# A change to a kernel

A Trainium2 kernel in raw Bass. Each change is traced through the code before it is run; then its result is given, and at the end why.

## The inputs

From the reference program:

~~~python
kernel_name = 'mk_conv_attn_hybrid_d4_conv_nhwc96_r4_de6c17'
~~~

The reference program's inputs, by name, type and shape:

~~~text
x: float32 [32, 56, 56, 24]
L0_conv_ln1_g: float32 [24]
L0_conv_ln1_b: float32 [24]
L0_conv_wq: float32 [24, 24]
L0_conv_wk: float32 [24, 24]
L0_conv_wv: float32 [24, 24]
L0_conv_wo: float32 [24, 24]
L0_conv_bo: float32 [24]
L0_conv_w1: float32 [24, 96]
L0_conv_b1: float32 [96]
L0_conv_w2: float32 [96, 24]
L0_conv_b2: float32 [24]
L0_conv_ln2_g: float32 [24]
L0_conv_ln2_b: float32 [24]
L1_conv_ln_w: float32 [24]
L1_conv_ln_b: float32 [24]
L1_conv_w_in: float32 [24, 96]
L1_conv_b_in: float32 [96]
L1_conv_conv_w: float32 [3, 3, 48, 24]
L1_conv_conv_b: float32 [24]
L2_attn_w1: float32 [48, 24]
L2_attn_bn1_gamma: float32 [48]
L2_attn_bn1_beta: float32 [48]
L2_attn_bn1_mean: float32 [48]
L2_attn_bn1_var: float32 [48]
L2_attn_r: float32 [48, 48]
L2_attn_i: float32 [48, 48]
L2_attn_rb: float32 [48]
L2_attn_ib: float32 [48]
L2_attn_w2: float32 [24, 48]
L2_attn_bn2_gamma: float32 [24]
L2_attn_bn2_beta: float32 [24]
L2_attn_bn2_mean: float32 [24]
L2_attn_bn2_var: float32 [24]
L2_ffn_W1: float32 [96, 24]
L2_ffn_b1: float32 [96]
L2_ffn_W2: float32 [24, 96]
L2_ffn_b2: float32 [24]
L3_attn_w1: float32 [48, 24]
L3_attn_bn1_gamma: float32 [48]
L3_attn_bn1_beta: float32 [48]
L3_attn_bn1_mean: float32 [48]
L3_attn_bn1_var: float32 [48]
L3_attn_r: float32 [48, 48]
L3_attn_i: float32 [48, 48]
L3_attn_rb: float32 [48]
L3_attn_ib: float32 [48]
L3_attn_w2: float32 [24, 48]
L3_attn_bn2_gamma: float32 [24]
L3_attn_bn2_beta: float32 [24]
L3_attn_bn2_mean: float32 [24]
L3_attn_bn2_var: float32 [24]
L3_ffn_W1: float32 [96, 24]
L3_ffn_b1: float32 [96]
L3_ffn_W2: float32 [24, 96]
L3_ffn_b2: float32 [24]
~~~

## The kernel

This version passes the check below. Parts that the changes do not touch are left out, as marked.

~~~python
import numpy as np
from contextlib import ExitStack
import concourse.bass as bass
from concourse import mybir
from concourse.alu_op_type import AluOpType as ALU
F32 = mybir.dt.float32
F16 = mybir.dt.float16
F8 = mybir.dt.float8e5
ACT = mybir.ActivationFunctionType
AX = mybir.AxisListType
B, HW, C = 32, 56, 24
NTOK = HW * HW
QI = 4
NQ = B // QI
RW = 32
WS, SHIFT, NH, DH = 7, 3, 3, 8
L = WS * WS
NW = HW // WS
TW = NW * L
HID = 96
HC = HID // RW
CI = 48
TR = 8
TT = TR * HW
# ... lines 25 to 30 stand in the diff
VW = DH + 1
PADL = 64
STEPS = NW * NW // 2
SIDE = PADL + L
HEADS_OF = [(0, 1), (2, 0), (1, 2)]
PADW = HW + 2
KEEP = [("center", 128), ("variance", 128), ("hmask", 3), ("wo", 128),
        ("bo", 1), ("b2", 1), ("cb", 1), ("f3", 2 * HW)]
NBN = 2 * (QI * CI + 2 * RW + 1)
RAW = [("d1", 128), ("d2", 128), ("wq", 128), ("wk", 128), ("wv", 3 * QI * 2 * VW), ("w1", HC * 128),
# ... lines 41 to 45 left out
       ("f1", 2 * HW), ("R0", PAIR), ("R1", PAIR), ("E0", 8 * PAIR), ("E1", 8 * PAIR)]
def offsets(table):
    at, out = 0, {}
# ... lines 49 to 65 left out
    at = GROUP_AT[g] + CR[g] * c
# ... lines 67 to 114 left out
def user_before(bank, k):
    same = [j for j in range(0 if k >= 0 else -NW, k) if bank(j) == bank(k)]
    return same[-1] if same else None
MLP_ORDER = [0, NW - 1] + list(range(1, NW - 1))
def rows_needed(i):
    rows = {(h - SHIFT) % HW // WS for h in range(TR * i, TR * i + TR)}
    return max(MLP_ORDER.index(w) for w in rows) + 1
def score_bank(k):
    return 2 if k < AHEAD and k % 2 else 0
def query_bank(u):
    return 6 if u else 5
def key_bank(u):
# ... lines 127 to 148 stand in the diff
    return n - scalar_fills(n)
FILLS = 2 * LAYER_STEPS
SC_FILLS, VE_FILLS = scalar_fills(FILLS), vector_fills(FILLS)
CHUNK = 6
def build_kernel(nc, x, keep, raw, g2, g4, out, nq=NQ):
    ctx = ExitStack()
    with ctx:
        def sb(name, shape, dt=F32):
            return ctx.enter_context(nc.sbuf_tensor(name, shape, dt))
# ... lines 158 to 170 stand in the diff
        sq = sb("sq", [128, 2, TT])
        lv = sb("lv", [128, 2, TT])
        rs = sb("rs", [128, 2, TT])
        wq = sb("wq", [128, 128])
        wk = sb("wk", [128, 128])
        wv = sb("wv", [128, 2, 2 * C])
        ident = sb("ident", [128, 128])
        spread = sb("spread", [128, 128])
        w1 = sb("w1", [128, HID])
        w2 = sb("w2", [HID, RW])
        wconv = sb("wconv", [128, 9, RW])
        mix1 = sb("mix1", [128, 2, QI * CI])
        mix2 = sb("mix2", [YR, 2, 2 * RW])
        ffn1 = sb("ffn1", [128, 2, HC, 128], F8)
        ffn2 = sb("ffn2", [128, 2, HC, 128], F8)
# ... lines 186 to 194 stand in the diff
        def K(name):
            at, n = KEEP_AT[name]
            return keep_sb[:, at:at + n]
        def R(name):
            at, n = RAW_AT[name]
            return area_h[:, at:at + n]
        xhc = xh[:, :].rearrange("p (w h) -> p w h", h=64)
        def part(area, at, *shape):
            n = int(np.prod(shape))
            v = area[:, at:at + n]
# ... lines 205 to 209 left out
        at = 0
        km, at = part(area_h, at, 2, NW, NH * L)
        qk, at = part(area_h, NTOK, 5, NW, PADL)
# ... lines 213 to 219 stand in the diff
        osb, at = part(area_y, 0, 2, TW)
        osn, at = part(area_y, at, 2, TW)
        lns, at = part(area_y, at, TW)
        rec, at = part(area_y, at, TW)
        assert at <= NTOK
        ring = area_z.rearrange("p (b u n) -> p b u n", b=2, n=NH * PADL)
        def value_blocks(b, jj):
            base = ring[64 * jj:64 * jj + L, b, :, 32 * jj:32 * jj + 1]
            return bass.AP(base.tensor, base.offset,
                           [*base.ap[0:1], [NH * PADL, 2 * NW], [PADL + DH, NH], [1, DH]])
        hid, _ = part(area_y, 0, 4, 2, TW)
        pad = area_t[:, 0:PADW * PADW].rearrange("p (h w) -> p h w", w=PADW)
        yc, at = [None, None], 0
        for g in range(GROUPS):
            yc[g], at = part(area_y, at, QI, CW[g])
# ... lines 235 to 246 stand in the diff
        at += HC * TT
        r16 = area_t[:, at:at + HC * TT // 2].bitcast(F16).rearrange("p (m n) -> p m n", m=HC)
        at += HC * TT // 2
        hq8 = area_t[:, at:at + HC * TT // 2].bitcast(F8).rearrange("p (b m n) -> p b m n", b=2, m=HC)
        at += HC * TT // 2
        o16 = area_t[:, at:at + TT].bitcast(F16).rearrange("p (b n) -> p b n", b=2)
        at += TT
        p16 = area_t[:, at:at + TT // 2].bitcast(F16)
        assert at + TT // 2 <= HW * PAIR
        loaded, tables_loaded = sem("weights_loaded"), sem("transform_tables_loaded")
        x_loaded, w2_loaded = sem("x_loaded"), sem("down_weights_loaded")
        stored = sem("quad_stored")
        su_pe, su_ve, su_sc = sem("setup_product"), sem("setup_vector"), sem("setup_root")
        centered, squared, var_made, logged, root, normed = (
            sem("centered"), sem("squared"), sem("variance_made"), sem("variance_logged"),
            sem("inverse_deviation"), sem("tile_normed"))
        q_made, k_made, v_made = sem("q_made"), sem("k_made"), sem("v_made")
        q_kept, k_kept, v_kept = sem("q_kept"), sem("k_kept"), sem("v_kept")
        q_masked, k_masked = sem("q_masked_by_head"), sem("k_masked_by_head")
        scored, maxed = sem("scores_made"), sem("row_max")
        max_turned, max_kept, max_rows = sem("max_turned"), sem("turned_max_kept"), sem("max_rows_written")
        cross, exped, weighed = sem("turned_scores_made"), sem("probs_ready"), sem("values_weighed")
# ... lines 269 to 275 stand in the diff
            sem("border_zeroed"), sem("conv_made"), sem("conv_negative_exp"), sem("conv_log"),
            sem("conv_sigmoid"), sem("silu_done"), sem("silu_at_its_image"), sem("conv_added"))
        terms_loaded, table_made, table_stored = (
# ... lines 279 to 284 stand in the diff
        f_up, f_half, f_relu, f_hid, f_down, f_out, f_bias, ffn_added = (
            sem("ffn_up"), sem("ffn_up_half"), sem("ffn_relu"), sem("ffn_hidden"), sem("ffn_down"),
            sem("ffn_down_half"), sem("ffn_biased"), sem("ffn_added"))
        passed_pe, passed_ve, passed_gp = sem("pe_passed"), sem("vector_passed"), sem("gpsimd_passed")
# ... lines 289 to 291 left out
        def _(sp):
            sp.dma_start(keep_sb[:, :], keep).then_inc(loaded, 16)
            sp.dma_start(area_h[:, 0:RAW_LOADED], raw[:, 0:RAW_LOADED]).then_inc(loaded, 16)
            sp.sem_inc(stored, 1)
            def load(q):
                sp.dma_start(xw[:, :], x[bass.ds(q, 1), :, :].rearrange("a p n -> (a p) n")
                             ).then_inc(x_loaded, 16)
            def store(q):
                for a, b in ((0, NT - 1), (NT - 1, NT)):
                    sp.wait_ge(ffn_added, q * 2 * NT + NT + b)
                    for j in range(QI):
                        sp.dma_start(out[bass.ds(q, 1), C * j:C * j + C, TT * a:TT * b].rearrange("a p n -> (a p) n"),
                                     xs[RW * j:RW * j + C, TT * a:TT * b]).then_inc(stored, 16)
            load(0)
            at = RAW_AT["m28"][0]
            sp.dma_start(m29[1:128, :], raw[0:127, at:at + QI * CI]).then_inc(m29_loaded, 16)
            sp.dma_start(m29[0:1, :], raw[127:128, at:at + QI * CI]).then_inc(m29_loaded, 16)
            at = RAW_AT["mix2_0"][0]
            for to, n, frm in ((0, CI, 0), (CI, 64 - CI, PAIR), (64, CI, CI)):
                sp.dma_start(down[to:to + n, :, :],
                             raw[frm:frm + n, at:at + 4 * RW].rearrange("p (l n) -> p l n", l=2)
                             ).then_inc(down_loaded, 16)
            for to, n, frm in ((0, HW, 0), (HW + 1, 64 - HW - 1, HW + 1), (64, HW, 0)):
                for u in range(2):
                    a, b = HW * u + frm, HW * u + frm + n
                    at = RAW_AT["f1"][0]
                    sp.dma_start(turns[to:to + n, u, :], raw[a:b, at:at + 2 * HW]).then_inc(terms_loaded, 16)
                    for l in range(2):
                        at = RAW_AT[f"R{l}"][0]
                        sp.dma_start(terms[to:to + n, l, u, :], raw[a:b, at:at + CI]).then_inc(terms_loaded, 16)
            for to in (HW, 64 + HW):
                for u in range(2):
                    sp.dma_start(turns[to:to + 1, u, :], g2[HW + u:HW + u + 1, 0, :]).then_inc(terms_loaded, 16)
                    for l in range(2):
                        at = RAW_AT[f"E{l}"][0] + PAIR * u
                        sp.dma_start(terms[to:to + 1, l, u, :], raw[0:1, at:at + CI]).then_inc(terms_loaded, 16)
            at = RAW_AT["w2"][0]
            for m in range(HC):
                sp.dma_start(w2[RW * m:RW * m + RW, :], raw[0:RW, at + 128 * m:at + 128 * m + RW]
# ... lines 331 to 341 stand in the diff
            def write_max_rows(q):
                for t in range(NW):
                    sp.wait_ge(max_kept, q * NW + t + 1)
                    sp.wait_ge(q_masked, q * NW + t + 1)
                    for j in range(QI):
                        g, jj = j // 2, j % 2
                        sp.dma_start(
                            qm[RW * j + 28:RW * j + 29, t % 3, :, :].rearrange("p w (h n) -> p (w h) n", n=L),
                            mxt[NW * NH * g:NW * NH * g + NW * NH, t % 2, PADL * jj:PADL * jj + L]
                        ).then_inc(max_rows, 16)
            def tables(q, between):
                if q == 0:
                    sp.wait_ge(max_rows, NW * 64)
                    load_transforms()
                sp.wait_ge(attended, q * NW + NW)
                sp.wait_ge(table_stored, 2 * CI // CHUNK * 16)
# ... lines 358 to 364 stand in the diff
                tables(q, lambda: load(q + 1))
                store(q)
            write_max_rows(nq - 1)
            tables(nq - 1, lambda: sp.sem_inc(x_loaded, 16))
            store(nq - 1)
            sp.wait_ge(stored, 1 + 32 * QI * nq)
# ... lines 371 to 378 stand in the diff
                    r = slice(64 * jj, 64 * jj + L)
                    for h, c in ((0, 24), (1, 25), (2, 26), (0, 27)):
                        o = PADL * h + RW * jj + c
# ... lines 382 to 387 stand in the diff
            gp.affine_select(ident[:, :], area_y[:, 0:128], [[-1, 128]], ALU.is_equal, 0.0,
                             base=0, channel_multiplier=1)
            gp.affine_select(spread[:, :].rearrange("p (j h d) -> p j h d", j=QI, h=RW // DH),
                             area_y[:, 0:128].rearrange("p (j h d) -> p j h d", j=QI, h=RW // DH),
                             [[-RW, QI], [-1, RW // DH], [0, DH]], ALU.is_equal, 0.0,
# ... lines 393 to 401 stand in the diff
                if n >= 1:
                    gp.wait_ge(table_stored, 16 * n)
                for u in range(2):
                    gp.tensor_tensor(
                        piece[:, u, :, :], terms[:, l, u, c0:c0 + CHUNK].unsqueeze(2).broadcast_to(whole),
                        turns[:, u, :].unsqueeze(1).broadcast_to(whole), ALU.mult).then_inc(table_made, 1)
                gp.wait_ge(table_made, 3 * n + 2)
                gp.tensor_tensor(piece[:, 0, :, :], piece[:, 0, :, :], piece[:, 1, :, :], ALU.add
                                 ).then_inc(table_made, 1)
                gp.wait_ge(table_made, 3 * n + 3)
                gp.dma_start(f1_all[l, :, 2 * HW * c0:2 * HW * (c0 + CHUNK)].rearrange("p (s n) -> p s n", n=2 * HW),
                             piece[:, 0, :, :]).then_inc(table_stored, 16)
            def input_pads():
# ... lines 415 to 426 stand in the diff
                gp.memset(pad[:, 0:1, :], 0.0)
                gp.memset(pad[:, HW + 1:HW + 2, :], 0.0)
                gp.memset(pad[:, 1:HW + 1, 0:1], 0.0)
# ... lines 430 to 433 left out
                for n_row, i in enumerate(MLP_ORDER):
                    gp.wait_ge(mlp_added, q * NW + n_row + 1)
                    gp.sem_inc(passed_gp, 1)
                    top = WS - SHIFT
                    rows = ((0, WS, WS * i + SHIFT),) if i < NW - 1 else (
# ... lines 439 to 441 left out
                    for a0, a1, h in rows:
                        for w0, we, b0, b1, c in cols:
                            n = (we - w0) * (b1 - b0)
                            ins = gp.tensor_copy(
                                ov[:, h:h + a1 - a0, c:c + n].rearrange("p h (w b) -> p h w b", b=b1 - b0),
# ... lines 447 to 463 stand in the diff
                at = h1[0:121, 0:1, 4 * j:4 * j + 1]
# ... lines 465 to 483 stand in the diff
            act.activation(R("var"), R("var"), ACT.Sqrt).then_inc(su_sc, 1)
            def square(q, which, i):
                k = LN_AT[which, i]
# ... lines 487 to 593 left out
            def mixer(q, l):
                for st in range(ST_FFN):
                    for j in range(ST_STEPS[st]):
                        n = step_of(l, st, j)
                        if on_scalar(n):
                            act.wait_ge(filled, q * FILLS + n + 1)
                            dst, src = mixer_move(st, j, n)
                            act.activation(dst, src, ACT.Relu if st in (ST_H, ST_F2) else ACT.Copy
                                           ).then_inc(sc_kept, 1)
            def ffn(q, l):
                for s in range(FFN_SLOTS):
# ... lines 605 to 617 left out
                    if 0 <= s - 1 < NT:
                        k = l * NT + s - 1
                        for m in range(HC):
# ... lines 621 to 623 left out
                            act.activation(a16[:, (s - 1) % 2, m, :], ps[:, 4 + m, 0:TT], ACT.Copy
# ... lines 625 to 633 left out
            for q in range(nq):
                window_attention(q)
                mlp(q)
                conv(q)
                for l in range(2):
                    mixer(q, l)
# ... lines 640 to 646 stand in the diff
                ve.wait_ge(su_ve, n_su[0])
            ve.wait_ge(loaded, 32)
            su(ve.tensor_scalar(R("var"), R("var"), EPS, None, ALU.add))
            ve.wait_ge(su_sc, 1)
            su(ve.reciprocal(R("var"), R("var")))
            su(ve.tensor_tensor(R("gamma"), R("gamma"), R("var"), ALU.mult))
            su(ve.tensor_tensor(R("mean"), R("mean"), R("gamma"), ALU.mult))
            su(ve.tensor_tensor(R("beta"), R("beta"), R("mean"), ALU.subtract))
            ve.wait_ge(down_loaded, 48)
            for l in range(2):
                a, b = l * QI * CI, (l + 1) * QI * CI
                su(ve.tensor_tensor(R("mean")[:, a:b], R("m28"), R("beta")[:, a:b], ALU.mult))
                su(ve.tensor_tensor(R("var")[:, a:b], R(f"mix1_{l}"), R("gamma")[:, a:b], ALU.mult))
                su(ve.tensor_tensor(mix1[:, l, :], R("var")[:, a:b], R("mean")[:, a:b], ALU.add))
                a = 2 * QI * CI + l * 2 * RW
                su(ve.tensor_tensor(mix2[:, l, :], down[0:YR, l, :],
                                    R("gamma")[0:YR, a:a + 2 * RW], ALU.mult))
# ... lines 664 to 696 left out
            def scale(q, which, i, o, **kw):
# ... lines 698 to 703 left out
                if kw:
                    ve.sem_inc(passed_ve, 1)
                ve.tensor_tensor(o, a, b, ALU.mult, **kw).then_inc(normed, 1)
# ... lines 707 to 713 left out
            def window_attention(q):
                for n in range(-8, STEPS + 5):
                    t, dw = n // 4, n % 4
                    k = n + AHEAD
                    if 0 <= k < STEPS:
# ... lines 719 to 722 left out
                        ve.tensor_reduce(
                            mx[0:SIDE, u % 2, :].rearrange("p (g c r) -> p g c r", g=2, c=4)[:, :, k % 4],
                            ps[0:SIDE, score_bank(k):score_bank(k) + 2, 0:6 * L].rearrange(
                                "p g (r n) -> p g r n", n=L),
                            AX.X, ALU.max).then_inc(maxed, 1)
                    if dw == 0 and 0 <= t - 2 < NW:
                        sl = slice(TW * (t - 2), TW * (t - 1))
                        ve.wait_ge(projected, q * NW + t - 1)
                        ve.scalar_tensor_tensor(xw[:, sl], ps[:, 5, 0:TW], K("bo"), xw[:, sl],
                                                ALU.add, ALU.add).then_inc(attended, 1)
                    if dw == 0 and 0 <= t - 3 < NW:
                        scale_windows(q, LN_WIN2, t - 3)
                    if dw == 1 and t + 2 < NW:
# ... lines 736 to 739 left out
                        ve.tensor_tensor(
                            km[:, u % 2, :, :].rearrange("p w (h n) -> p w h n", n=L),
                            ks[:, u % 3, :, 0:L].unsqueeze(2).broadcast_to([128, NW, NH, L]),
                            K("hmask").unsqueeze(1).unsqueeze(3).broadcast_to([128, NW, NH, L]),
                            ALU.mult).then_inc(k_masked, 1)
                    if dw == 2 and 0 <= t + 1 < NW:
# ... lines 746 to 752 stand in the diff
                            ins = ve.tensor_copy(
                                value_blocks(u % 2, jj),
                                ps[64 * jj:64 * jj + L, 7, 0:NW * 2 * C].rearrange(
                                    "p (u h d) -> p u h d", h=NH, d=DH))
                        ins.then_inc(v_kept, 1)
                    if dw == 3 and t + 2 < NW:
# ... lines 759 to 762 left out
                        ve.tensor_tensor(
                            qm[:, u % 3, :, :].rearrange("p w (h n) -> p w h n", n=L),
                            qs[:, u % 2, :, 0:L].unsqueeze(2).broadcast_to([128, NW, NH, L]),
                            K("hmask").unsqueeze(1).unsqueeze(3).broadcast_to([128, NW, NH, L]),
                            ALU.mult).then_inc(q_masked, 1)
                    if dw == 2 and 0 <= t - 1 < NW:
# ... lines 769 to 771 left out
                        ve.tensor_tensor(osn[:, (t - 1) % 2, :], osb[:, (t - 1) % 2, :], rec, ALU.mult
                                         ).then_inc(out_normed, 1)
            def mlp(q):
                for i in range(NW):
# ... lines 776 to 778 left out
                    ve.scalar_tensor_tensor(xw[:, sl], ps[:, down_bank(i), 0:TW], K("b2"), xw[:, sl],
                                            ALU.add, ALU.add).then_inc(mlp_added, 1)
            def conv(q):
                for i in range(NT):
                    scale_conv(q, i)
                for g in range(GROUPS):
                    for p in range(2):
# ... lines 786 to 788 left out
                        ve.scalar_tensor_tensor(o, ps[:, 4 * g + 2 * p:4 * g + 2 * p + 2, 0:CW[g]], K("cb"), o,
                                                ALU.add, ALU.mult).then_inc(silued, 1)
                    for c in range(CHUNKS):
                        sl = chunk_rows(g, c)
                        ve.wait_ge(conv_moved, (q * GROUPS + g) * CHUNKS + c + 1)
                        ve.tensor_tensor(xs[:, sl], xs[:, sl], ps[:, 4 * g + c, 0:CW[g]], ALU.add
# ... lines 795 to 799 left out
            def mixer(q, l):
                for st in range(ST_FFN):
                    for j in range(ST_STEPS[st]):
# ... lines 803 to 810 stand in the diff
                            ins.then_inc(ve_kept, 1)
            def ffn(q, l):
                o = l * (HC + 1)
                for s in range(FFN_SLOTS):
                    if s < NT:
                        n = step_of(l, ST_FFN, s)
                        ve.wait_ge(filled, q * FILLS + n + 1)
                        sl = slice(TT * s, TT * s + TT)
                        ve.scalar_tensor_tensor(xs[:, sl], ps[:, 7, 0:TT], bn_bias[:, l:l + 1],
                                                xs[:, sl], ALU.add, ALU.add).then_inc(ve_kept, 1)
                    if 0 <= s - 1 < NT:
                        scale(q, LN_FFN(l), s - 1, xq8[:, TT * (s - 1):TT * s], saturate=False)
# ... lines 823 to 826 left out
                    if 0 <= s - 2 < NT:
# ... lines 828 to 831 left out
                        ve.tensor_scalar(p16, o16[:, s % 2, :], fb[:, o + HC:o + HC + 1], None,
                                         ALU.add).then_inc(f_bias, 1)
                        ve.wait_ge(f_bias, q * 2 * NT + k + 1)
                        sl = slice(TT * (s - 2), TT * (s - 1))
                        ve.tensor_tensor(xs[:, sl], xs[:, sl], p16, ALU.add).then_inc(ffn_added, 1)
                    if 0 <= s - 1 < NT:
                        b, k = (s - 1) % 2, l * NT + s - 1
                        for m in range(HC):
# ... lines 840 to 842 left out
                            ve.tensor_scalar(r16[:, m, :], a16[:, b, m, :], fb[:, o + m:o + m + 1],
                                             0.0, ALU.add, ALU.max).then_inc(f_relu, 1)
                        ve.wait_ge(f_relu, (q * 2 * NT + k + 1) * HC)
                        if k >= 2:
                            ve.wait_ge(f_down, q * 2 * NT + k - 1)
                        ve.sem_inc(passed_ve, 1)
# ... lines 849 to 854 stand in the diff
                mlp(q)
                conv(q)
                for l in range(2):
# ... lines 858 to 860 left out
        def _(pe):
            def mm(o, a, b, start=True, stop=True):
                return pe.matmul(o, a, b, start=start, stop=stop)
            pe.wait_ge(loaded, 32)
            mm(ps[:, 0, 0:128], R("d1"), R("wq")).then_inc(su_pe, 1)
            mm(ps[:, 0, 128:256], R("d1"), R("wk")).then_inc(su_pe, 1)
            mm(ps[:, 0, 256:256 + 3 * QI * 2 * VW], R("d1"), R("wv")).then_inc(su_pe, 1)
            mm(ps[:, 1, 0:HC * 128], R("d2"), R("w1")).then_inc(su_pe, 1)
            mm(ps[0:CI, 1, HC * 128:HC * 128 + RW], R("win")[0:RW, :], R("d3")[0:RW, :]).then_inc(su_pe, 1)
            def conv_weights():
                pe.wait_ge(su_ve, N_WIN)
                mm(ps[:, 0, 0:9 * RW], R("d1")[0:CI, :], R("conv")[0:CI, :]).then_inc(su_pe, 1)
            def keep_busy(bank, n):
# ... lines 874 to 892 left out
            def norm(q, which):
# ... lines 894 to 901 left out
                pe.wait_ge(pads_ready, 3)
            def first_keys(q):
                xt = xh[:, 0:TW]
                mm(ps[:, key_bank(0), 0:TW], wk[:, :], xt).then_inc(k_made, 1)
                mm(ps[:, query_bank(0), 0:TW], wq[:, :], xt).then_inc(q_made, 1)
            def window_attention(q):
                def quadrants(bank, still, moving, w, dst):
                    for j in range(QI):
                        g, jj = j // 2, j % 2
                        r = slice(RW * j, RW * j + RW)
                        ins = mm(ps[PADL * jj:PADL * jj + PADL, bank + g, dst:dst + NH * L],
# ... lines 913 to 919 stand in the diff
                    t, dw = n // 4, n % 4
                    k = n + AHEAD
                    if 0 <= k < STEPS:
# ... lines 923 to 930 left out
                        pe.sem_inc(passed_pe, 1)
                        for i in range(2):
                            ins = quadrants(score_bank(k), qs[:, u % 2], km[:, u % 2], 2 * (k % 4) + i, NH * L * i)
                        ins.then_inc(scored, 1)
                    if 0 <= n < STEPS:
# ... lines 936 to 941 left out
                        pe.sem_inc(passed_pe, 1)
# ... lines 943 to 962 left out
                    if dw == 0 and 1 <= t + 2 < NW:
# ... lines 964 to 969 left out
                        mm(ps[:, 7, 0:TW], wk[:, :], xt).then_inc(k_made, 1)
# ... lines 971 to 974 left out
                        mm(ps[:, 6, 0:TW], wq[:, :], xt).then_inc(q_made, 1)
                    if dw == 1 and 0 <= t - 1 < NW:
# ... lines 977 to 979 left out
                        mm(ps[:, 5, 0:TW], spread[:, :], osb[:, (t - 1) % 2, :]).then_inc(sum_spread, 1)
# ... lines 981 to 992 left out
                    if dw == 3 and 0 <= t - 1 < NW:
                        pe.wait_ge(out_normed, q * NW + t)
                        mm(ps[:, 5, 0:TW], K("wo"), osn[:, (t - 1) % 2, :]).then_inc(projected, 1)
# ... lines 996 to 1004 left out
            def mlp(q):
                pe.wait_ge(w2_loaded, 16 * HC)
                for i in range(NW + 1):
                    if i < NW:
# ... lines 1009 to 1014 left out
                        for p in range(2):
# ... lines 1016 to 1018 left out
                            pe.sem_inc(passed_pe, 1)
# ... lines 1020 to 1024 left out
                    if i >= 1:
# ... lines 1026 to 1029 left out
                        pe.sem_inc(passed_pe, 1)
# ... lines 1031 to 1034 left out
            def conv(q):
# ... lines 1036 to 1038 left out
                def tap(g, n):
                    dy, dx = n // 3, n % 3
                    pe.sem_inc(passed_pe, 1)
# ... lines 1042 to 1048 left out
                def move(g):
                    pe.wait_ge(silued, (q * GROUPS + g + 1) * 2)
                    pe.sem_inc(passed_pe, 1)
# ... lines 1052 to 1097 left out
                move(1)
                for i in range(1, NT):
                    variance_mix(i)
                    if i + 2 < NT:
# ... lines 1102 to 1112 stand in the diff
                    pe.wait_ge(ve_kept, q * VE_FILLS + vector_fills(n))
                f3 = K("f3").rearrange("p (r n) -> p r n", r=2)
                keep_busy(5, 2)
                pe.wait_ge(normed, ln_count(q, LN_AT[LN_MIX(l), NT - 1]))
                pe.wait_ge(extra, q * 2 + l + 1)
                for j in range(ST_STEPS[ST_H]):
                    n = step_of(l, ST_H, j)
                    bank_free(n)
                    pe.sem_inc(passed_pe, 1)
                    for i in range(4):
                        w = 4 * j + i
                        for g in range(2):
                            r = slice(64 * g, 64 * g + 64)
                            ins = mm(ps[r, bank_of(n), PAIR * i:PAIR * i + PAIR],
                                     xhc[r, w, :], mix1[r, l, PAIR * g:PAIR * g + PAIR])
# ... lines 1128 to 1187 stand in the diff
                    if s < NT:
                        if s >= 3:
                            pe.wait_ge(f_out, q * 2 * NT + l * NT + s - 2)
                        elif s >= 1:
                            pe.wait_ge(ve_kept, q * VE_FILLS + vector_fills(step_of(l, ST_FFN, s)))
# ... lines 1193 to 1200 stand in the diff
                        pe.wait_ge(f_half, (q + 1) * 2 * NT * HC)
                        first_keys(q + 1)
                    if 0 <= s - 1 < NT:
# ... lines 1204 to 1208 left out
                    if 0 <= s - 2 < NT:
                        i = s - 2
                        k = q * 2 * NT + l * NT + i
                        if s < NT:
                            pe.wait_ge(ve_kept, q * VE_FILLS + vector_fills(step_of(l, ST_FFN, s) + 1))
# ... lines 1214 to 1216 left out
                        pe.sem_inc(passed_pe, 1)
                        for m in range(HC):
                            ins = mm(ps[:, 7, 0:TT], ffn2[:, l, m, :], hq8[:, i % 2, m, :],
                                     start=m == 0, stop=m == HC - 1)
                        ins.then_inc(f_down, 1)
                    if 0 <= s - 1 < NT:
# ... lines 1223 to 1227 left out
                        for m in range(HC):
                            if i >= 1:
                                pe.wait_ge(f_half, (k - 1) * HC + m + 1)
                            pe.sem_inc(passed_pe, 1)
                            mm(ps[:, 4 + m, 0:TT], ffn1[:, l, m, :], xq8[:, TT * i:TT * i + TT]
                               ).then_inc(f_up, 1)
                    if s < NT:
                        pe.wait_ge(ve_kept, q * VE_FILLS + vector_fills(step_of(l, ST_FFN, s) + 1))
# ... lines 1236 to 1257 left out
    at, n = offsets(table)
# ... lines 1259 to 1278 left out
def _constants():
# ... lines 1280 to 1299 left out
    w, k1, k2 = np.ogrid[:HW, :HW, :HW]
    a = 2 * np.pi * (w * (k1 + HW * k2) % NTOK) / NTOK
    g2 = np.zeros((120, HW, 2, HW))
# ... lines 1303 to 1305 left out
    k1, n2, n1 = np.ogrid[:HW, :HW, :HW]
    a = 2 * np.pi * (k1 * (n2 + HW * n1) % NTOK) / NTOK
    g4 = np.zeros((120, HW, HW))
# ... lines 1309 to 1315 left out
def kernel(**inputs):
# ... lines 1317 to 1319 left out
    c, g2, g4 = _constants()
# ... lines 1321 to 1397 left out
~~~

## The check

Each version is built for the chip and then run in the instruction-level simulator with its race detector on. The run must end, and the outputs must be finite and agree with the reference within bounds. A version can fail by a data race, a semaphore race, a deadlock, NaN or inf, wrong values, a read of memory that it has not written, or a refusal by the build. The simulator fills memory that was never written with NaN and refuses most reads of bytes that still belong to an earlier tile.

## Change 1, to the kernel above

~~~diff
--- before.py
+++ after.py
@@ -25,6 +25,7 @@
 NT = HW // TR
 EPS = 1e-5
 BIG = 1e30
+LARGE = 3.4028234e38
 AHEAD = 6
 PAIR = 2 * CI
 YR = 64 + CI
@@ -127,22 +128,34 @@
     return 7 if u else 4
 def down_bank(i):
     return 6 + (i + 1) % 2
-ST_H, ST_F1, ST_F2 = 0, 1, 2
-ST_STEPS = [HW // 4, 2 * CI // 4, 2 * HW // 4, PAIR // 8, HW // 8, PAIR // 8, HW // 8, NT]
-ST_FFN = 7
+ST_H, ST_F1, ST_F2, ST_I1, ST_I2, ST_FFN = range(6)
+FOLDS = 14
+HALF = HW // 2 + 1
+ST_STEPS = [HW // 4, CI // 4, FOLDS + 2, 2 * CI // 8, HW // 4, NT]
 MIX_STEPS = sum(ST_STEPS[:ST_FFN])
 LAYER_STEPS = sum(ST_STEPS)
-def ST_I1(a):
-    return 3 + 2 * a
-def ST_I2(a):
-    return 4 + 2 * a
 def step_of(l, stage, j=0):
     return l * LAYER_STEPS + sum(ST_STEPS[:stage]) + j
+def stage_of(n):
+    n %= LAYER_STEPS
+    for stage, steps in enumerate(ST_STEPS):
+        if n < steps:
+            return stage, n
+        n -= steps
 def bank_of(n):
-    return n % LAYER_STEPS % 8
+    stage, j = stage_of(n)
+    if stage in (ST_F1, ST_F2):
+        return 2 * (j % 4)
+    return j % 8
+def step_before(n):
+    stage, j = stage_of(n)
+    deep = 4 if stage in (ST_F1, ST_F2) else 8
+    return n - deep if j >= deep else None
 def on_scalar(n):
-    n %= LAYER_STEPS
-    return n < MIX_STEPS and n % 2 == 0
+    stage, j = stage_of(n)
+    if stage == ST_F2:
+        return j >= FOLDS
+    return stage != ST_FFN and j % 2 == 0
 def scalar_fills(n):
     return sum(on_scalar(i) for i in range(n))
 def vector_fills(n):
@@ -158,13 +171,14 @@
         def sem(name):
             return ctx.enter_context(nc.semaphore(name))
         keep_sb = sb("keep_sb", [128, KEEP_N])
-        g2_sb = sb("g2_sb", [121, HW, 3 * HW])
+        g2_sb = sb("g2_sb", [120, HALF, 3 * HW])
         turns = sb("turns", [121, 2, 2 * HW])
         terms = sb("terms", [121, 2, 2, CI])
         piece = sb("piece", [121, 2, CHUNK, 2 * HW])
         f1_all = nc.dram_tensor("f1_all", (2, 121, CI * 2 * HW), F32, kind="Internal").ap()
         spike = sb("spike", [128, 1])
-        g4_sb = sb("g4_sb", [120, HW, HW])
+        g4_sb = sb("g4_sb", [122, HW, 2, HW])
+        clip = sb("clip", [112, 2])
         xw = sb("xw", [128, NTOK])
         xs = sb("xs", [128, NTOK])
         act_bias = sb("act_bias", [128, 2])
@@ -186,9 +200,9 @@
         fb8 = sb("fb8", [128, 2 * (HC + 1)], F8)
         fb = sb("fb", [128, 2 * (HC + 1)])
         bn_bias = sb("bn_bias", [128, 2])
-        area_hz = sb("area_hz", [128, 2 * 64 * PAIR])
+        area_hz = sb("area_hz", [128, 2 * NTOK + 64 * PAIR])
         area_ty = sb("area_ty", [128, HW * PAIR + NTOK + HW * 64])
-        area_h, area_z = area_hz[:, 0:64 * PAIR], area_hz[:, 64 * PAIR:]
+        area_h, area_z = area_hz[:, 0:2 * NTOK], area_hz[:, 2 * NTOK:]
         area_t, area_y = area_ty[:, 0:HW * PAIR], area_ty[:, HW * PAIR:HW * PAIR + NTOK]
         xh = area_ty[:, HW * PAIR + NTOK:]
         ps = ctx.enter_context(nc.psum_tensor("ps", [128, 8, 512], F32))
@@ -213,7 +227,7 @@
         qs, ks = qk[:, 0:2], qk[:, 2:5]
         mx, at = part(area_h, at, 2, 2 * NW * NH)
         mxt, at = part(area_h, at, 2, SIDE)
-        assert at <= 64 * PAIR
+        assert at <= 2 * NTOK
         qm, at = part(area_t, 0, 3, NW, NH * L)
         pt, at = part(area_t, at, 2, 2, 6 * L)
         assert at <= HW * PAIR
@@ -235,12 +249,16 @@
         assert at <= NTOK
         h1 = area_h[:, 0:CI * 120].rearrange("p (s w) -> p s w", w=120)
         f1s = area_z[:, 0:CI * 2 * HW].rearrange("p (s n) -> p s n", n=2 * HW)
-        zz = [area.rearrange("p (s k) -> p s k", k=64) for area in (area_h, area_z)]
+        zz = [area_h[:, CI * 2 * HALF * a:CI * 2 * HALF * (a + 1)].rearrange("p (s k) -> p s k", k=HALF)
+              for a in range(2)]
+        def zcols(a, c, m):
+            at = 2 * HALF * (CI * a + c)
+            return area_h[0:112, at:at + m]
         vv = area_t[:, :].rearrange("p (n s) -> p n s", s=PAIR)
         tt = area_ty[:, 0:2 * HW * PAIR].rearrange("p (r k s) -> p r k s", r=2, s=PAIR)
         m29, at = part(area_t, 0, QI * CI)
         down, at = part(area_t, at, 2, 2 * RW)
-        yy = [area_y[:, :], area_h[:, 0:NTOK]]
+        yy = area_h[:, 0:2 * NTOK].rearrange("p (g n) -> p g n", g=2)
         xq8 = area_t[:, 0:NTOK // 4].bitcast(F8)
         at = NTOK // 4
         a16 = area_t[:, at:at + HC * TT].bitcast(F16).rearrange("p (b m n) -> p b m n", b=2, m=HC)
@@ -269,7 +287,8 @@
         out_kept, sum_spread, sum_logged, sum_inverted = (
             sem("pair_out_kept"), sem("sums_spread"), sem("sum_logged"), sem("sum_inverted"))
         out_normed, projected, attended = sem("out_normed"), sem("projected"), sem("attention_added")
-        ring_ready, pads_ready = sem("value_ring_zeroed"), sem("mixer_pads_zeroed")
+        ring_ready, pads_ready = sem("value_ring_zeroed"), sem("ring_area_zeroed")
+        gaps_zeroed, signs_made = sem("last_table_zeroed"), sem("turn_signs_made")
         up_made, geglu, down_made, mlp_added, reordered = (
             sem("mlp_up"), sem("gelu_done"), sem("mlp_down"), sem("mlp_added"), sem("tile_reordered"))
         border, conved, neg_exped, log1ped, sigmoided, silued, conv_moved, conv_added = (
@@ -279,6 +298,7 @@
             sem("terms_loaded"), sem("table_product"), sem("table_stored"))
         table_loaded, m29_loaded, down_loaded = (
             sem("table_loaded"), sem("spike_rows_loaded"), sem("mixer_down_weights_loaded"))
+        half_folded = sem("back_half_clipped")
         extra, filled, sc_kept, ve_kept = (
             sem("input_pads_set"), sem("mixer_filled"), sem("mixer_kept_by_scalar"),
             sem("mixer_kept_by_vector"))
@@ -331,11 +351,13 @@
                              ).then_inc(w2_loaded, 16)
             def load_transforms():
                 for r in (0, 64):
-                    sp.dma_start(g2_sb[r:r + HW + 1, :, HW:3 * HW], g2[0:HW + 1, :, :]).then_inc(tables_loaded, 16)
-                    sp.dma_start(g2_sb[r:r + HW, :, 0:HW], g2[64:64 + HW, :, 0:HW]).then_inc(tables_loaded, 16)
-                    sp.dma_start(g2_sb[r + HW:r + HW + 1, :, 0:HW], g2[HW + 2:HW + 3, :, 0:HW]
-                                 ).then_inc(tables_loaded, 16)
-                sp.dma_start(g4_sb[:, :, :], g4).then_inc(tables_loaded, 16)
+                    sp.dma_start(g2_sb[r:r + HW, :, HW:3 * HW], g2[0:HW, 0:HALF, :]).then_inc(tables_loaded, 16)
+                    sp.dma_start(g2_sb[r:r + HW, :, 0:HW], g2[64:64 + HW, 0:HALF, 0:HW]).then_inc(tables_loaded, 16)
+                sp.wait_ge(gaps_zeroed, 1)
+                for r in (0, 64):
+                    for g in range(2):
+                        sp.dma_start(g4_sb[r + HALF * g:r + HALF * (g + 1), :, g, :], g4[r:r + HALF, :, :]
+                                     ).then_inc(tables_loaded, 16)
             def load_table(q, l):
                 sp.dma_start(f1s[0:121, :, :], f1_all[l].rearrange("p (s n) -> p s n", n=2 * HW)
                              ).then_inc(table_loaded, 16)
@@ -358,7 +380,7 @@
                 load_table(q, 0)
                 sp.wait_ge(reordered, q * NW + NW)
                 between()
-                sp.wait_ge(filled, q * FILLS + step_of(0, ST_I2(1)))
+                sp.wait_ge(filled, q * FILLS + step_of(0, ST_F2))
                 load_table(q, 1)
             for q in range(nq - 1):
                 write_max_rows(q)
@@ -371,8 +393,9 @@
         @block.gpsimd
         def _(gp):
             def zero_ring():
-                gp.memset(qk[:, :, :, L:PADL], 0.0)
                 gp.memset(area_z, 0.0).then_inc(pads_ready, 1)
+            def zero_key_pads():
+                gp.memset(qk[:, :, :, L:PADL], 0.0).then_inc(ring_ready, 1)
             def ones_in_ring():
                 gp.sem_inc(passed_gp, 1)
                 for jj in range(2):
@@ -382,6 +405,7 @@
                         ins = gp.memset(ring[r, :, :, o:o + 1], 1.0)
                 ins.then_inc(ring_ready, 1)
             gp.wait_ge(su_ve, N_SETUP_VE)
+            zero_key_pads()
             zero_ring()
             gp.memset(area_y[:, 0:128], 1.0).then_inc(pads_ready, 1)
             gp.wait_ge(pads_ready, 2)
@@ -393,9 +417,20 @@
                              base=-C, channel_multiplier=1).then_inc(pads_ready, 1)
             gp.wait_ge(pads_ready, 3)
             ones_in_ring()
+            gp.wait_ge(ring_ready, 2)
+            gp.memset(g4_sb[:, :, :, :], 0.0).then_inc(gaps_zeroed, 1)
+            gp.wait_ge(gaps_zeroed, 1)
+            gp.memset(clip[:, :], 0.0).then_inc(signs_made, 1)
+            gp.wait_ge(signs_made, 1)
+            gp.affine_select(clip[:, 0:1], clip[:, 0:1], [[0, 1]], ALU.is_ge, -LARGE,
+                             base=HW - 1, channel_multiplier=-1)
+            gp.affine_select(clip[:, 1:2], clip[:, 1:2], [[0, 1]], ALU.is_ge, LARGE,
+                             base=-HW, channel_multiplier=1).then_inc(signs_made, 1)
             gp.wait_ge(loaded, 32)
-            gp.wait_ge(ring_ready, 1)
             gp.wait_ge(terms_loaded, 30 * 16)
+            back = turns[:, :, HW + HALF:2 * HW]
+            gp.tensor_scalar(back, back, -1.0, None, ALU.mult).then_inc(signs_made, 1)
+            gp.wait_ge(signs_made, 3)
             whole = [121, CHUNK, 2 * HW]
             for n in range(2 * CI // CHUNK):
                 l, c0 = n // (CI // CHUNK), CHUNK * (n % (CI // CHUNK))
@@ -415,12 +450,6 @@
                 gp.memset(xhc[:, 1:HW, HW:64], 0.0)
                 gp.memset(xhc[:, 0, HW + 1:64], 0.0)
                 gp.tensor_copy(xhc[:, 0, HW:HW + 1], spike[:, :]).then_inc(extra, 1)
-            def middle_pads(q, l):
-                gp.wait_ge(filled, q * FILLS + step_of(l, ST_F2))
-                gp.sem_inc(passed_gp, 1)
-                for z in zz:
-                    ins = gp.memset(z[:, :, HW:64], 0.0)
-                ins.then_inc(pads_ready, 1)
             for q in range(nq):
                 gp.wait_ge(attended, q * NW + NW)
                 gp.sem_inc(passed_gp, 1)
@@ -447,17 +476,18 @@
                                 xv[:, i, a0:a1, w0:we, b0:b1])
                     ins.then_inc(reordered, 1)
                 input_pads()
-                middle_pads(q, 0)
-                gp.wait_ge(filled, q * FILLS + step_of(0, ST_I1(0)))
+                gp.wait_ge(filled, q * FILLS + step_of(0, ST_I1))
                 gp.sem_inc(passed_gp, 1)
                 input_pads()
-                middle_pads(q, 1)
-                gp.wait_ge(filled, q * FILLS + step_of(1, ST_I2(1)))
+                gp.wait_ge(filled, q * FILLS + step_of(1, ST_I2))
                 gp.sem_inc(passed_gp, 1)
                 zero_ring()
-                gp.wait_ge(pads_ready, 3 + 3 * q + 3)
+                gp.wait_ge(pads_ready, 3 + q + 1)
                 ones_in_ring()
-                gp.wait_ge(ring_ready, q + 2)
+                gp.wait_ge(filled, q * FILLS + FILLS)
+                gp.sem_inc(passed_gp, 1)
+                zero_key_pads()
+                gp.wait_ge(ring_ready, 2 * q + 4)
         def mixer_move(stage, j, n):
             bank = bank_of(n)
             if stage == ST_H:
@@ -465,19 +495,22 @@
                 dst = bass.AP(at.tensor, at.offset, [*at.ap[0:1], [64, 2], [120, CI], [1, 4]])
                 return dst, ps[0:121, bank, 0:4 * PAIR].rearrange("p (w a s) -> p a s w", a=2, s=CI)
             if stage == ST_F1:
-                s0 = CI * (j % 2) + 4 * (j // 2)
-                return (tt[0:120, :, :, s0:s0 + 4].rearrange("p r k s -> p (r k) s"),
-                        ps[0:120, bank, 0:TT].rearrange("p (s n) -> p n s", n=2 * HW))
+                return (tt[0:120, :, :, 8 * j:8 * j + 8].rearrange("p r k (s g) -> p (r k) s g", g=2),
+                        ps[0:120, bank:bank + 2, 0:TT].rearrange("p g (s n) -> p n s g", n=2 * HW))
             if stage == ST_F2:
-                k0 = 4 * (j // 2)
-                return (zz[j % 2][0:112, :, k0:k0 + 4],
-                        ps[0:112, bank, 0:4 * PAIR].rearrange("p (k s) -> p s k", s=PAIR))
-            a = (stage - 3) // 2
-            if stage == ST_I1(a):
-                return (vv[0:120, :, 8 * j:8 * j + 8],
-                        ps[0:120, bank, 0:TT].rearrange("p (s n) -> p n s", n=HW))
-            return (yy[a][0:YR, :].rearrange("p (h w) -> p h w", w=HW)[:, :, 8 * j:8 * j + 8],
-                    ps[0:YR, bank, 0:TT].rearrange("p (w h) -> p h w", h=HW))
+                return (zz[j % 2][0:112, :, 0:HALF:HALF - 1].rearrange("p s k -> p k s"),
+                        ps[0:112, bank, 0:2 * PAIR].rearrange("p (k s) -> p k s", k=2))
+            if stage == ST_I1:
+                c = 8 * (j // 2)
+                return (vv[0:122, :, CI * (j % 2) + c:CI * (j % 2) + c + 8],
+                        ps[0:122, bank, 0:TT].rearrange("p (s n) -> p n s", n=HW))
+            return (yy[0:YR, :, :].rearrange("p g (h w) -> p (g h) w", w=HW)[:, :, 4 * j:4 * j + 4],
+                    ps[0:YR, bank, 0:TT].rearrange("p (w h) -> p h w", h=2 * HW))
+        def folded(j, n):
+            w = min(4, HALF - 2 - 4 * (j // 2))
+            dst = zz[j % 2][0:112, :, 1 + 4 * (j // 2):1 + 4 * (j // 2) + w]
+            src = ps[0:112, bank_of(n):bank_of(n) + 2, :].rearrange("p b (i s) -> p s (b i)", i=2)
+            return dst, src[:, PAIR:2 * PAIR, 0:w], src[:, 0:PAIR, 0:w]
         @block.scalar
         def _(act):
             act.wait_ge(su_ve, 1)
@@ -640,7 +673,7 @@
                     ffn(q, l)
         @block.vector
         def _(ve):
-            n_su = [0]
+            n_su, n_half = [0], [0]
             def su(ins):
                 n_su[0] += 1
                 ins.then_inc(su_ve, 1)
@@ -746,7 +779,7 @@
                         u = t + 1
                         ve.wait_ge(v_made, q * NW + u + 1)
                         if u == 0:
-                            ve.wait_ge(ring_ready, q + 1)
+                            ve.wait_ge(ring_ready, 2 * q + 2)
                         if u >= 2:
                             ve.wait_ge(weighed, q * STEPS + 4 * u - 4)
                         for jj in range(2):
@@ -803,8 +836,17 @@
                         n = step_of(l, st, j)
                         if not on_scalar(n):
                             ve.wait_ge(filled, q * FILLS + n + 1)
+                            if st == ST_F2:
+                                dst, back, front = folded(j, n)
+                                ve.tensor_scalar(dst, back, clip[:, 0:1], clip[:, 1:2], ALU.max, ALU.min
+                                                 ).then_inc(half_folded, 1)
+                                n_half[0] += 1
+                                ve.wait_ge(half_folded, n_half[0])
+                                ve.scalar_tensor_tensor(dst, front, 0.0, dst, ALU.max, ALU.add
+                                                        ).then_inc(ve_kept, 1)
+                                continue
                             dst, src = mixer_move(st, j, n)
-                            if st in (ST_H, ST_F2):
+                            if st == ST_H:
                                 ins = ve.tensor_scalar(dst, src, 0.0, None, ALU.max)
                             else:
                                 ins = ve.tensor_copy(dst, src)
@@ -849,6 +891,7 @@
                         ve.tensor_copy(hq8[:, b, :, :], r16, saturate=False).then_inc(f_hid, 1)
             for i in range(NW):
                 scale_windows(0, LN_FIRST, i)
+            ve.wait_ge(signs_made, 2)
             for q in range(nq):
                 window_attention(q)
                 scale_windows(q, LN_WIN2, NW - 1)
@@ -913,7 +956,7 @@
                                  still[r, w, :], moving[r, w, :])
                     return ins
                 pe.wait_ge(normed, q * LN_N + NW)
-                pe.wait_ge(ring_ready, q + 1)
+                pe.wait_ge(ring_ready, 2 * q + 2)
                 if q >= 1:
                     pe.wait_ge(f_out, q * 2 * NT)
                 for n in range(-8, STEPS + 4):
@@ -1102,11 +1145,12 @@
                         center_mix(i + 2)
             def mixer(q, l):
                 def bank_free(n):
-                    if n % LAYER_STEPS >= 8:
-                        if on_scalar(n - 8):
-                            pe.wait_ge(sc_kept, q * SC_FILLS + scalar_fills(n - 7))
+                    k = step_before(n)
+                    if k is not None:
+                        if on_scalar(k):
+                            pe.wait_ge(sc_kept, q * SC_FILLS + scalar_fills(k + 1))
                         else:
-                            pe.wait_ge(ve_kept, q * VE_FILLS + vector_fills(n - 7))
+                            pe.wait_ge(ve_kept, q * VE_FILLS + vector_fills(k + 1))
                 def all_kept(n):
                     if scalar_fills(n):
                         pe.wait_ge(sc_kept, q * SC_FILLS + scalar_fills(n))
@@ -1128,60 +1172,66 @@
                     ins.then_inc(filled, 1)
                 all_kept(step_of(l, ST_F1))
                 pe.wait_ge(table_loaded, q * 32 + l * 16 + 16)
-                for j in range(0, ST_STEPS[ST_F1], 2):
+                for j in range(ST_STEPS[ST_F1]):
                     n = step_of(l, ST_F1, j)
                     bank_free(n)
-                    bank_free(n + 1)
                     pe.sem_inc(passed_pe, 1)
                     for i in range(4):
-                        c, o = 2 * j + i, 2 * HW * i
+                        c, o = 4 * j + i, 2 * HW * i
                         for g in range(2):
                             r = slice(64 * g, 64 * g + HW + 1)
-                            ins = mm(ps[0:120, bank_of(n + g), o:o + 2 * HW], h1[r, c, :], f1s[r, c, :])
-                            if i == 3:
-                                ins.then_inc(filled, 1)
+                            ins = mm(ps[0:120, bank_of(n) + g, o:o + 2 * HW], h1[r, c, :], f1s[r, c, :])
+                    ins.then_inc(filled, 1)
                 all_kept(step_of(l, ST_F2))
-                pe.wait_ge(tables_loaded, 16 * 7)
-                for j in range(0, ST_STEPS[ST_F2], 2):
+                pe.wait_ge(tables_loaded, 16 * 8)
+                def spectrum(k1, bank, o, moving):
+                    for r in range(2):
+                        for a in range(2):
+                            rows = slice(64 * a, 64 * a + HW)
+                            b = tt[rows, r, k1:HW - k1 + 1:HW - 2 * k1, :] if moving == 2 else tt[rows, r, k1, :]
+                            ins = mm(ps[0:112, bank + 2 * a, o:o + moving * PAIR],
+                                     g2_sb[rows, k1, HW - HW * r:3 * HW - HW * r], b, start=r == 0, stop=r == 1)
+                            if r == 1:
+                                yield ins
+                for j in range(0, FOLDS, 2):
                     n = step_of(l, ST_F2, j)
                     bank_free(n)
                     bank_free(n + 1)
                     pe.sem_inc(passed_pe, 1)
+                    last = min(4, HALF - 2 - 2 * j) - 1
+                    for i in range(last + 1):
+                        for ins in spectrum(2 * j + 1 + i, bank_of(n) + i // 2, 256 * (i % 2), 2):
+                            if i == last:
+                                ins.then_inc(filled, 1)
+                n = step_of(l, ST_F2, FOLDS)
+                bank_free(n)
+                bank_free(n + 1)
+                pe.sem_inc(passed_pe, 1)
+                for ins in spectrum(0, bank_of(n), 0, 1):
+                    pass
+                for ins in spectrum(HALF - 1, bank_of(n), PAIR, 1):
+                    ins.then_inc(filled, 1)
+                all_kept(step_of(l, ST_I1))
+                for j in range(ST_STEPS[ST_I1]):
+                    n = step_of(l, ST_I1, j)
+                    bank_free(n)
+                    pe.sem_inc(passed_pe, 1)
+                    for i in range(8):
+                        c, o = 8 * (j // 2) + i, HW * i
+                        mm(ps[0:64, bank_of(n), o:o + HW], zcols(j % 2, c, 64), f3[0:112, 0, :])
+                        ins = mm(ps[64:122, bank_of(n), o:o + HW], zcols(j % 2, c, 2 * HALF), f3[0:112, 1, :])
+                    ins.then_inc(filled, 1)
+                all_kept(step_of(l, ST_I2))
+                for j in range(ST_STEPS[ST_I2]):
+                    n = step_of(l, ST_I2, j)
+                    bank_free(n)
+                    pe.sem_inc(passed_pe, 1)
                     for i in range(4):
-                        k1 = 2 * j + i
-                        for r in range(2):
-                            for a in range(2):
-                                rows = slice(64 * a, 64 * a + HW)
-                                ins = mm(ps[0:112, bank_of(n + a), PAIR * i:PAIR * i + PAIR],
-                                         g2_sb[rows, k1, HW - HW * r:3 * HW - HW * r],
-                                         tt[rows, r, k1, :], start=r == 0, stop=r == 1)
-                                if i == 3 and r == 1:
-                                    ins.then_inc(filled, 1)
-                for a in range(2):
-                    if a == 0:
-                        all_kept(step_of(l, ST_I1(0)))
-                        pe.wait_ge(pads_ready, 3 + 3 * q + l + 1)
-                    for j in range(ST_STEPS[ST_I1(a)]):
-                        n = step_of(l, ST_I1(a), j)
-                        bank_free(n)
-                        for i in range(8):
-                            s, o = 8 * j + i, HW * i
-                            mm(ps[0:64, bank_of(n), o:o + HW], zz[a][0:112, s, :], f3[0:112, 0, :])
-                            ins = mm(ps[64:120, bank_of(n), o:o + HW], zz[a][0:112, s, 0:HW],
-                                     f3[0:112, 1, :])
-                        ins.then_inc(filled, 1)
-                    all_kept(step_of(l, ST_I2(a)))
-                    for j in range(ST_STEPS[ST_I2(a)]):
-                        n = step_of(l, ST_I2(a), j)
-                        bank_free(n)
-                        pe.sem_inc(passed_pe, 1)
-                        for i in range(8):
-                            n2 = 8 * j + i
-                            mm(ps[0:64, bank_of(n), HW * i:HW * i + HW],
-                               vv[0:120, n2, 0:64], g4_sb[:, n2, :])
-                            ins = mm(ps[64:YR, bank_of(n), HW * i:HW * i + HW],
-                                     vv[0:120, n2, CI:PAIR], g4_sb[:, n2, :])
-                        ins.then_inc(filled, 1)
+                        n2, o = 4 * j + i, 2 * HW * i
+                        b = g4_sb[:, n2, :, :].rearrange("p g h -> p (g h)")
+                        mm(ps[0:64, bank_of(n), o:o + 2 * HW], vv[0:122, n2, 0:64], b)
+                        ins = mm(ps[64:YR, bank_of(n), o:o + 2 * HW], vv[0:122, n2, CI:PAIR], b)
+                    ins.then_inc(filled, 1)
                 all_kept(step_of(l, ST_FFN))
             def ffn(q, l):
                 for s in range(FFN_SLOTS):
@@ -1193,8 +1243,8 @@
                         for g in range(2):
                             for a in range(2):
                                 o = 64 * g + RW * a
-                                ins = mm(ps[o:o + RW, 7, 0:TT], mix2[:, l, RW * g:RW * g + RW],
-                                         yy[a][0:YR, TT * s:TT * s + TT])
+                                ins = mm(ps[o:o + RW, 7, 0:TT], mix2[:, l, RW * a:RW * a + RW],
+                                         yy[0:YR, g, TT * s:TT * s + TT])
                         ins.then_inc(filled, 1)
                     if l == 1 and s == NT + 1 and q + 1 < nq:
                         pe.wait_ge(normed, ln_count(q, LN_AT[LN_WIN1, 0]))
~~~

### Trace

1. Hunks in order.
- `LARGE` added.
- Stages become `ST_STEPS` = [14, 12, 16, 12, 14, 7]; new `bank_of`, `step_before`, `on_scalar`.
- `g2_sb` [120,29,168], `g4_sb` [122,56,2,56], new `clip`.
- `area_h` 6272 words, `area_z` 6144; assert bound follows.
- `zz` with k = 29, `zcols`, `yy` wholly in `area_h`.
- New semaphores `gaps_zeroed`, `signs_made`, `half_folded`.
- `load_transforms`: 8 DMAs; second `load_table` waits at `ST_F2`.
- `zero_key_pads` split off; GpSimd zeroes `g4_sb`, builds `clip`, negates part of `turns`.
- `middle_pads` removed; `pads_ready`, `ring_ready` recounted.
- `mixer_move`, `folded`, vector fold, vector waits.
- PE mixer rewritten; FFN operands swap g and a.

2. Space. Per partition `g2_sb` goes 37632 to 19488 B, `g4_sb` 12544 to 25088 B, `area_hz` +512 B, `clip` is small. The net is a fall of about 5 KB. The assert: 3136 + 2560 + 96 + 226 = 6018 ≤ 6272.

3. Counts.
- `tables_loaded`: 4 + 4 DMAs, PE waits `16 * 8`.
- `pads_ready`: 3 in setup, then one per quad; the wait is `3 + q + 1`.
- `ring_ready`: setup gives 2, each quad adds 2. PE and vector wait `2 * q + 2` (2, 4, … 16), GpSimd waits `2 * q + 4`. Every wait takes a full pair.
- `signs_made`: vector waits 2. Can the `turns` increment stand in for the second `affine_select`? The Trainium skill, "GPSIMD Engine Reference", says an instruction completes only when all eight cores are done, and each core starts the next one after its share of the last. A count of 2 therefore covers both columns of `clip`.
- GpSimd reaches `gaps_zeroed` and `signs_made` needing only `su_ve` and its own counts, so no cycle forms.

4. Removed `middle_pads` took its `filled` wait, its increment and PE's `pads_ready` wait. What does `zcols(…, 64)` now read past its 58 columns? The next channel's block, complete after `all_kept(step_of(l, ST_I1))`. The last case, a = 1, c = 47, reads 5510..5573, while `zz` ends at 5568. Word 5568 = 46·120 + 48 is `h1[46, 48:54]`, written by `ST_H` on partitions 0:121. The values are finite and reach `vv` rows 58..63, which meet `g4_sb` rows 58..63. Those stay zero: the DMAs fill rows 0–57 and 64–121, after `sp.wait_ge(gaps_zeroed, 1)`.

5. Banks.
- F1: j = 0 uses 0,1; j = 3 uses 6,7; j = 4 uses 0,1 after step 0 is kept; j = 11 uses 6,7 after step 7. The two row tiles g write different banks.
- F2: pair j = 0 has a = 0 in 0,1 and a = 1 in 2,3, equal to `bank_of(n + 1)` = 2. Pair j = 2 uses 4–7. Pair j = 4 waits steps 0, 1. Pair j = 12 uses 0–3 and waits 8, 9. Step 14 uses 4 and 6 and waits 10, 11.
- At the last i the a = 0 increment releases banks 0,1 while PE still writes bank 3. Scalar reads 4 and 6 while vector may still read 0–3. No bank is shared.
- H, I1, I2 use `j % 8` with depth 8; `all_kept` precedes F1 to FFN, and H's banks are unchanged.

6. Accumulation in `spectrum`. The order is r0a0, r0a1 (both start, different banks), r1a0, r1a1. The Trainium skill, "PSUM — Partial Sum Buffer", warns that a starting matmul clears the bits of the whole bank. Here the group at offset 0 has closed before the one at 256 starts, and only bits are cleared. Columns 256..447 fit the bank.

7. Fold indices. k1 = 2j + 1 + i gives 1..4 at j = 0, 13..16 at j = 6, and 25..27 at j = 12 (`last` = 2). `folded` has w = 4, and w = 3 at j = 12, 13, with `dst` from 1 + 4(j//2). `(b i)` merges with stride 256, and only written columns 0:192 of each half are read. `k1:HW - k1 + 1:HW - 2 * k1` selects k1 and 56 − k1. Steps 14, 15 write k = 0 and 28 through `0:HALF:HALF - 1`. All 29 columns of `zz` are written. One `filled` increment falls per step: 14 + 2.

8. Fold instructions. Each has one PSUM tensor input; both pointer scalars are fp32. The read of `dst` follows `ve.wait_ge(half_folded, n_half[0])`. Provided `affine_select` keeps the input where the test holds, as `spread` uses it, `clip` is (0, LARGE) for p ≤ 55 and (−LARGE, 0) for p ≥ 56. `LARGE` rounds to the largest finite fp32.

9. Values. Negating `turns` columns 85..111 conjugates T[w, k1'] for k1' = 29..55, after `terms_loaded` and before the products (`signs_made` 3). With the `g2` twiddle of k = k1 + 56·k2, the conjugated T[w, 56 − k1] yields conj X[3136 − k]. The conjugate of its ReLU is max(·,0) on the real rows and min(·,0) on the imaginary rows, which is the clip. For a real-part output, adding it at k is exact. The lines that fill the real and imaginary parts of `g2`, `g4` and `f3` are left out; the printed angles fit this reading.

10. Layout. F1 writes `tt` at s = 2c + g. `zcols` at 58(48a + c) covers s = 2c, 2c + 1, so I1 rows are (g, k1). `vv` columns are 48a + c, and `g4_sb` is block-diagonal in g. I2 gives rows (a, c) and columns (g, h), 4·112 = 448. FFN picks block a of `mix2` and `yy[:, g]`, output at 64g + 32a as before.

11. Overlaps in `area_h`. `zz` overwrites `h1` after a `filled` count past F1; `yy` overwrites `zz` after a count past I1. `yy[1]` (3136..6271) covers `qk`, `mx`, `mxt`.
- `zero_key_pads` waits `q * FILLS + FILLS`, the last FFN read of `yy`.
- `first_keys(q + 1)` is issued at s = NT + 1, after those matmuls. The skill page "PSUM — Partial Sum Buffer" gives matmul completion in program order, so `k_made` and `q_made` imply the reads are done.
- The scalar copies into `qs`, `ks` are left out.
- Vector writes `mx` and `km` after its own wait on the last fill.
- PE reads the pads after `ring_ready`.

12. `area_z` now holds only `f1s` and the ring. `load_table(q, 1)` waits for all of F1 in layer 0. `zero_ring` waits past F1 of layer 1. The next `load_table(q + 1, 0)` waits `attended`, which follows vector's `ring_ready` wait. `input_pads` waits `step_of(0, ST_I1)`, when the last read of `tt` over `xh` is done.

13. No fault follows from the printed lines. The riskiest new access is the memset of `qk` pads inside `yy[1]`, closed by `gp.wait_ge(filled, q * FILLS + FILLS)`. Next comes the `zcols` over-read, made harmless by the zeroed rows behind `gaps_zeroed`. The remaining risk is in the unprinted table conventions and scalar copies. The version is expected to pass.

Verdict before the run: it passes the check (chance of passing: 77 in 100).

### Result

The version failed with a data race.

~~~text
RaceCondition: Serialization hazard (Pool instruction with Q7 core 0 writing SBUF partitions 64-79 then Pool instruction with Q7 core 4 writing SBUF partitions 64-79): the earlier instruction is Pool instruction #133 and engine Pool is only synchronized with Pool instructions through #125 when the current instruction issues; two Q7 cores both reading, or both writing, the same 16 SBUF partitions at the same time can corrupt data and hang the Pool engine (seen on trn2 hardware). Make the Pool engine wait for the earlier instruction's completion before it issues the current one.
Earlier instruction:
I-840 :  PL Memset out=[dt.float32@area_hz_set+800955:[[12416, 49], [192, 32]]] mode=Const constant=1065353216  update:S[value_ring_zeroed]++1
Current instruction:
I-843 :  PL Memset out=[dt.float32@area_hz_set+3185:[[12416, 128], [64, 40], [1, 15]]] mode=Const constant=0  update:S[value_ring_zeroed]++1
~~~

## Trying a fix

The earlier memset, I-840, starts at 800955 = 64·12416 + 6331, and 6331 = 6272 + 59: `area_z` on partitions 64–112, the last write of `ones_in_ring`. Cores are counted from the operand's start, so core 0 has partitions 64–79. The current I-843 starts at 3185 = 3136 + 49, the `qk` pads on all 128 partitions, where core 4 has 64–79. In the quad loop the change put `zero_key_pads()` after `ones_in_ring()`; the `filled` wait between them concerns PE, and `ring_ready` is waited on only afterwards. A repair can make GpSimd await the ones: 2 from setup, 2q from earlier quads, 1 now, so 2q + 3. Other printed changes of start partition already wait: `pads_ready` before the ones, `ring_ready` 2 in setup, `2 * q + 4` at the loop's end.

~~~diff
--- before.py
+++ after.py
@@ -485,4 +485,5 @@
                 gp.wait_ge(pads_ready, 3 + q + 1)
                 ones_in_ring()
+                gp.wait_ge(ring_ready, 2 * q + 3)
                 gp.wait_ge(filled, q * FILLS + FILLS)
                 gp.sem_inc(passed_gp, 1)
~~~

The count 2q + 3 is reached only when the last memset of `ones_in_ring` completes, so the pad memset then meets no unfinished Pool write. Its own increment, 2q + 4, comes after the new wait, and the waits for `2 * q + 2` and `2 * q + 4` keep their counts. The ones need nothing after this wait, so no cycle forms, and no space is added. The remaining risk is a later race or wrong values, hidden until now by this stop in the first quad. Chance of passing: 82 in 100.

The patched version passed the check.

The run confirms that the missing wait was the fault; the patched version was not run on a chip. The patch is a cure that adds only the needed order and keeps all of the change. "Other printed changes of start partition already wait" is too wide: inside `ones_in_ring` the start moves from 0 to 64 with no wait, harmlessly, since partitions 0–48 and 64–112 do not meet.

## Why change 1 failed

The message's own rule decides: two Q7 cores may not both write the same 16 partitions at once, even on disjoint bytes. Before the change, `gp.wait_ge(ring_ready, q + 2)` directly followed the ones. The Trainium skill, "GPSIMD Engine Reference", agrees that consecutive Pool instructions are no barrier. On trn2 such a meeting can corrupt data and hang the engine; whether it happens depends on timing.

The trace in hindsight. Step 11 closed the new memset with "`zero_key_pads` waits `q * FILLS + FILLS`, the last FFN read of `yy`". That puts it after PE's fills and whatever they waited for, which does not include `ones_in_ring()`. No step looked at its predecessor on GpSimd, `ones_in_ring()`, or asked whether disjoint bytes on one engine need a wait.

Step 3 knew that each core starts the next instruction after its share of the last, but used this only for `clip`. Its "Every wait takes a full pair" is right, and it means that no wait on `ring_ready` stands between the two increments of a pair in the quad loop. Step 4 listed lost waits only for `middle_pads`.

In setup the diff does put a wait, `gp.wait_ge(ring_ready, 2)`, directly after `ones_in_ring()`.

Step 13's "No fault follows from the printed lines" is false: it named the right instruction and the wrong closing line.

To carry over. When a change moves a GpSimd compute instruction, or the wait that followed one, check its neighbours on the GpSimd queue. Where two such instructions both write, or both read, the same partitions through operands that start at different partitions, so that different cores serve them, a wait or an explicit drain between them must cover the earlier one's completion, even where their bytes are disjoint.
